# Vision transformer block with attention and a soft mixture-of-experts feed-forward

A Trainium2 kernel in raw Bass, and a series of changes to it. Each change is traced through the code, then its result is given.

The kernel embeds patches, runs layer norm and 64-token attention, then sends the normalised tokens through 32 experts of 32 slots each in eight groups of four. Each engine runs its own instruction stream: on all but the sync engine a staggered `wave` over four 128-token tiles first, then on every engine `groups`, whose body for expert e issues `f1(e + 1)` and `f2(e)` on PE. Expert weights are loaded into four slots of `rawA` and `rawC`, then split into high and low parts in two-deep buffers such as `w1h` and `w2s`, chosen by expert parity, so that the matmuls can sum the products of the parts. The scalar engine makes the GELU and the high parts of the weights and slot inputs, the vector engine makes both parts of the hidden values, the vector engine and Pool make the other low parts, Pool makes the dispatch weights, and the sync engine moves expert outputs into `eog` for `combine`. Counting semaphores order the engines: inside `groups` each producer adds a fixed number per expert or per group, and each consumer waits for a count that grows with the expert or group index.

## The inputs

The reference program's inputs, by name, type and shape:

~~~text
x: float32 [8, 3, 128, 128]
L0_tok_W: float32 [192, 768]
L0_tok_b: float32 [192]
L0_attn_wq: float32 [192, 192]
L0_attn_bq: float32 [192]
L0_attn_wk: float32 [192, 192]
L0_attn_bk: float32 [192]
L0_attn_wv: float32 [192, 192]
L0_attn_bv: float32 [192]
L0_attn_wo: float32 [192, 192]
L0_attn_bo: float32 [192]
L0_ffn_phi: float32 [192, 32, 32]
L0_ffn_scale: float32 [1]
L0_ffn_w1: float32 [32, 192, 768]
L0_ffn_b1: float32 [32, 768]
L0_ffn_w2: float32 [32, 768, 192]
L0_ffn_b2: float32 [32, 192]
~~~

## The kernel

This version passes the check below.

~~~python
import concourse.bass as bass
from concourse import mybir
from contextlib import ExitStack
F32 = mybir.dt.float32
F32R = mybir.dt.float32r
ALU = mybir.AluOpType
ACT = mybir.ActivationFunctionType
AX = mybir.AxisListType
P = 128
B, L, D = 8, 64, 192
DC = D - P
NT = B * L // P
PK = 6
E, S, H = 32, 32, 768
HT = H // P
ROWS = S * B
EG = 4
NG = E // EG
GC = EG * S
EO_IN = 2 * 16
LN_EPS = 1e-5
L2_EPS2 = 1e-24
SB = S // 2
def vit_block(nc, xT, wtokT, rowbias, wattnAB, wattnC, bqkAB, bqkC, phi, scale, b2, wA, wC, out):
    out_v = out.rearrange("b l d -> (b l) d").rearrange("(t p) d -> p t d", p=P)
    ctx = ExitStack()
    with ctx:
        def sb(name, shape, dt=F32):
            return ctx.enter_context(nc.sbuf_tensor(name, shape, dt))
        def sem(name):
            return ctx.enter_context(nc.semaphore(name))
        rawA = sb("rawA", [P, EG, H + HT * D + HT])
        rawC = sb("rawC", [DC, EG, H])
        w1h = sb("w1h", [P, 2, H], F32R)
        w1l = sb("w1l", [P, 2, H], F32R)
        w1c = sb("w1c", [P, 2, H], F32R)
        w2s = sb("w2s", [P, 2, HT, 2 * D], F32R)
        xABh = sb("xABh", [P, EG, ROWS], F32R)
        xABl = sb("xABl", [P, EG, ROWS], F32R)
        xCh = sb("xCh", [P, EG, ROWS], F32R)
        xCl = sb("xCl", [P, EG, ROWS], F32R)
        hf = sb("hf", [P, 2 * HT * ROWS])
        hh = sb("hh", [P, 2, HT, ROWS], F32R)
        hl = sb("hl", [P, 2, HT, ROWS], F32R)
        eol = sb("eol", [P, 2, D])
        eot = sb("eot", [P, 2, D])
        eog = sb("eog", [P, B, D])
        cws = sb("cws", [P, NT, GC])
        cwT = sb("cwT", [P, NT * P])
        dwn = sb("dwn", [P, NT, GC])
        pe_exp = sb("pe_exp", [P, NT, E * S])
        gate = sb("gate", [P, NT, E])
        gexp = sb("gexp", [P, NT, E])
        gateT = sb("gateT", [E, NT * P])
        xnp = sb("xnp", [P, B, D + DC])
        ident = sb("ident", [P, P])
        ones = sb("ones", [P, P])
        mhalf = sb("mhalf", [P, E * S // P])
        h = sb("h", [P, NT, D])
        xn = sb("xn", [P, NT, D])
        xT2 = sb("xT2", [P, 2, NT * P])
        v = sb("v", [P, NT, D])
        rb = sb("rb", [P, 3, D])
        wat = sb("wat", [P, 4, D])
        watC = sb("watC", [DC, 4, D])
        bqk = sb("bqk", [P, 2])
        bqk_c = sb("bqk_c", [DC, 2])
        phA = sb("phA", [P, E * S])
        phC = sb("phC", [DC, E * S])
        scl = sb("scl", [P, 1])
        b2s = sb("b2s", [E, D])
        st = sb("st", [P, NT, 6])
        mv = sb("mv", [P, NT, 2])
        ve = sb("ve", [P, NT])
        rstd = sb("rstd", [P, NT])
        rve = sb("rve", [P, NT])
        pw = sb("pw", [P, NT, 2])
        pwr = sb("pwr", [P, NT, 2])
        f2n = sb("f2n", [P, NT])
        pss = sb("pss", [P, E * S // P])
        pinv = sb("pinv", [P, E * S // P])
        nmx = sb("nmx", [P, NT])
        asum = sb("asum", [P, NT])
        arec = sb("arec", [P, NT])
        mE = sb("mE", [P, NT, E])
        nM = sb("nM", [P, NT])
        tE = sb("tE", [P, NT, E])
        sE = sb("sE", [P, NT, E])
        rE = sb("rE", [P, NT, E])
        uE = sb("uE", [P, NT, E])
        uS = sb("uS", [P, NT])
        ru = sb("ru", [P, NT])
        xTs = pe_exp[:, 0:3, :].rearrange("p a n -> p (a n)").rearrange("p (k t) -> p k t", k=PK)
        phsq = pe_exp[:, 3, :]
        wtk = eog[:, 0:PK, :]
        qA, kA = hf[:, 0:512], hf[:, 512:1024]
        qC, kC = hf[0:DC, 1024:1536], hf[0:DC, 1536:2048]
        yA, yC = hf[:, 2048:2560], hf[0:DC, 2560:3072]
        phsqC = hf[0:DC, 2048:3072]
        dsc = phsq.rearrange("p (c n) -> p c n", n=P)
        prob = cws
        probT = cwT
        R = ctx.enter_context(nc.psum_tensor("R", [P, 4, 512], F32))
        EO = ctx.enter_context(nc.psum_tensor("EO", [P, 2, 512], F32))
        Y = ctx.enter_context(nc.psum_tensor("Y", [P, 2, 512], F32))
        G = 3
        tok_in, bias_in, attn_in, phi_in, b2_in = (sem(n) for n in ("tok_in", "bias_in", "attn_in", "phi_in", "b2_in"))
        w1_in = [sem(f"w1_in{s}") for s in range(EG)]
        w2_in = [sem(f"w2_in{s}") for s in range(EG)]
        eo_in = [sem(f"eo_in{s}") for s in range(EG)]
        out_done = sem("out_done")
        const_up, id_up = sem("const_up"), sem("id_up")
        tok_mm, ve_up, rstd_up, xn1_up = (sem(n) for n in ("tok_mm", "ve_up", "rstd_up", "xn1_up"))
        t1_mm, x1T_up, qk_mm, v_mm, qk_up, v_up = (sem(n) for n in ("t1_mm", "x1T_up", "qk_mm", "v_mm", "qk_up", "v_up"))
        sc_mm, nmx_up, exp_up, prob_up, pT_mm, pT_up = (sem(n) for n in ("sc_mm", "nmx_up", "exp_up", "prob_up", "pT_mm", "pT_up"))
        y_mm, y_up, o_mm, h2_up, pw_up, pwr_up = (sem(n) for n in ("y_mm", "y_up", "o_mm", "h2_up", "pw_up", "pwr_up"))
        hb_up, xn2_up, t2_mm, xnT_up, xnp_up, fin_up = (sem(n) for n in ("hb_up", "xn2_up", "t2_mm", "xnT_up", "xnp_up", "fin_up"))
        phsq_up, phss_mm, phss_up, pinv_up, dsc_up, dsc_mm, phin_up = (
            sem(n) for n in ("phsq_up", "phss_mm", "phss_up", "pinv_up", "dsc_up", "dsc_mm", "phin_up"))
        lg_mm, lgm_up, lge_up, nM_up, tE_up, rE_up, gate_up, gT_mm, gT_up = (
            sem(n) for n in ("lg_mm", "lgm_up", "lge_up", "nM_up", "tE_up", "rE_up", "gate_up", "gT_mm", "gT_up"))
        link_s = sem("dve_link")
        w1_hi, w1_lo, w2_hi, w2_lo = (sem(n) for n in ("w1_hi", "w1_lo", "w2_hi", "w2_lo"))
        f1_bank, gelu_bank, h_hi, h_lo = (sem(n) for n in ("f1_bank", "gelu_bank", "h_hi", "h_lo"))
        f2_bank, eo_cp, eo_add = (sem(n) for n in ("f2_bank", "eo_cp", "eo_add"))
        cws_up, cwT_mm, cwT_up, comb = (sem(n) for n in ("cws_up", "cwT_mm", "cwT_up", "comb"))
        dwn_up = sem("dwn_up")
        sl_mm, sl_hi, sl_lo = (sem(n) for n in ("sl_mm", "sl_hi", "sl_lo"))
        block = ctx.enter_context(nc.Block())
        def wait(eng, s, value):
            if not isinstance(value, int) or value > 0:
                eng.wait_ge(s, value)
        def groups(eng, body):
            body(0, True, False)
            with eng.Fori(1, NG - 1) as j:
                body(j, False, False)
            body(NG - 1, False, True)
        def load(slot, e):
            nc.sync.dma_start(rawA[:, slot, 0:H], wA[bass.ds(e, 1), :, 0:H]).then_inc(w1_in[slot], 16)
            nc.sync.dma_start(rawC[:, slot, :], wC[bass.ds(e, 1), :, :]).then_inc(w1_in[slot], 16)
            nc.sync.dma_start(rawA[:, slot, H:], wA[bass.ds(e, 1), :, H:]).then_inc(w2_in[slot], 16)
        def slot_bank(q):
            return R[:, (G, 0, 1, 2)[q], :].rearrange("p (b n) -> p n b", b=4)
        def images(x, half):
            return x[:, :, :].rearrange("p e (s b) -> p (e s) b", b=B)[:, :, 4 * half:4 * half + 4]
        def logit_banks(t):
            return Y[:, :, :] if t % 2 == 0 else R[:, t - 1:t + 1, :]
        def wave(*stages):
            for step in range(NT + max(lag for _, lag in stages)):
                for stage, lag in stages:
                    if 0 <= step - lag < NT:
                        stage(step - lag)
        @block.sync
        def _(sp):
            sp.dma_start(phA[:, :], phi[0:P, :]).then_inc(phi_in, 16)
            sp.dma_start(phC[:, :], phi[P:D, :]).then_inc(phi_in, 16)
            sp.dma_start(wtk, wtokT).then_inc(tok_in, 16)
            for a in range(2):
                sp.dma_start(xTs[:, 3 * a:3 * a + 3, :], xT[:, 3 * a:3 * a + 3, :]).then_inc(tok_in, 16)
            sp.dma_start(rb[:, :, :], rowbias.partition_broadcast(P)).then_inc(bias_in, 16)
            sp.dma_start(scl[:, :], scale.partition_broadcast(P)).then_inc(bias_in, 16)
            sp.dma_start(wat[:, :, :], wattnAB).then_inc(attn_in, 16)
            sp.dma_start(watC[:, :, :], wattnC).then_inc(attn_in, 16)
            sp.dma_start(bqk[:, :], bqkAB).then_inc(attn_in, 16)
            sp.dma_start(bqk_c[:, :], bqkC).then_inc(attn_in, 16)
            for e in range(EG):
                load(e, e)
            sp.dma_start(b2s[:, :], b2).then_inc(b2_in, 16)
            def body(j, first, last):
                for i in range(EG):
                    e = j * EG + i
                    for r in range(2):
                        sp.wait_ge(eo_add, e * 2 + (r + 1))
                        if i == 0 and r == 0:
                            wait(sp, comb, j)
                        at = S * i + SB * r
                        sp.dma_start(eog[at:at + SB, :, :], eot[:, r, :]).then_inc(eo_in[i], 16)
                    if not last:
                        sp.wait_ge(w1_lo, e + 1)
                        sp.wait_ge(w2_lo, e + 1)
                        sp.wait_ge(gelu_bank, e * 3 + 3)
                        load(i, e + EG)
            groups(sp, body)
            for t in range(2):
                sp.wait_ge(fin_up, t + 1)
                sp.dma_start(out_v[:, 2 * t:2 * t + 2, :], xn[:, 2 * t:2 * t + 2, :]).then_inc(out_done, 16)
            sp.wait_ge(out_done, 32)
        @block.gpsimd
        def _(pool):
            nc.gpsimd.memset(ident[:, :], 0.0).then_inc(id_up, 1)
            nc.gpsimd.memset(ones[:, :], 1.0).then_inc(const_up, 1)
            nc.gpsimd.memset(mhalf[:, :], -0.5).then_inc(const_up, 1)
            pool.wait_ge(id_up, 1)
            nc.gpsimd.affine_select(out=ident[:, :], in_=ident[:, :], compare_op=ALU.not_equal, fill=1.0, base=0,
                                    pattern=[[-1, P]], channel_multiplier=1).then_inc(id_up, 1)
            nc.gpsimd.memset(prob[:, :, :], 0.0).then_inc(const_up, 1)
            nc.gpsimd.memset(xnp[:, :, :], 0.0).then_inc(const_up, 1)
            pool.wait_ge(const_up, 4)
            pool.wait_ge(phss_up, 1)
            nc.gpsimd.tensor_tensor(pinv[:, :], pss[:, :], mhalf[:, :], ALU.pow).then_inc(pinv_up, 1)
            def pow1(t):
                pool.wait_ge(ve_up, t + 1)
                nc.gpsimd.tensor_tensor(rstd[:, t:t + 1], ve[:, t:t + 1], mhalf[:, 0:1], ALU.pow).then_inc(rstd_up, 1)
            def pow2(t):
                pool.wait_ge(pw_up, t + 1)
                nc.gpsimd.tensor_tensor(pwr[:, t, :], pw[:, t, :], mhalf[:, 0:2], ALU.pow).then_inc(pwr_up, 1)
            def w2_split(e, par, slot):
                pool.wait_ge(w2_hi, e + 1)
                nc.gpsimd.tensor_tensor(w2s[:, par, :, D:2 * D],
                                        rawA[:, slot, H:H + HT * D].rearrange("p (t d) -> p t d", t=HT),
                                        w2s[:, par, :, 0:D].bitcast(F32), ALU.subtract).then_inc(w2_lo, 1)
            def spread(t):
                pool.wait_ge(xn2_up, t + 1)
                for a in range(2):
                    r = slice(L * a, L * a + L)
                    if a:
                        pool.wait_ge(xnp_up, 2 * t + a)
                    else:
                        pool.wait_ge(pwr_up, min(t + 2, NT))
                    nc.gpsimd.tensor_copy(xnp[r, 2 * t + a, 0:D], xn[r, t, :])
                    nc.gpsimd.tensor_copy(xnp[r, 2 * t + a, D:], xn[r, t, P:D]).then_inc(xnp_up, 1)
                pool.wait_ge(xnp_up, 2 * t + 2)
            wave((pow1, 0), (pow2, 3), (spread, 4))
            def experts_of(x, j, t):
                return x[:, t, bass.ds(j * EG, EG)].unsqueeze(2).broadcast_to([P, EG, S])
            def weights(dst, j, t, scales):
                return nc.gpsimd.tensor_tensor(
                    dst[:, t, :].rearrange("p (e s) -> p e s", s=S),
                    pe_exp[:, t, bass.ds(j * GC, GC)].rearrange("p (e s) -> p e s", s=S),
                    experts_of(scales, j, t), ALU.mult)
            for t in range(NT):
                pool.wait_ge(rE_up, t + 1)
                weights(dwn, 0, t, rE).then_inc(dwn_up, 1)
            w2_split(0, 0, 0)
            pool.wait_ge(gate_up, 1)
            def body(j, first, last):
                for i in range(EG):
                    if i == 0:
                        wait(pool, cwT_mm, j)
                        for t in range(NT):
                            x = weights(cws, j, t, gexp)
                        x.then_inc(cws_up, 1)
                    if i == 1 and not last:
                        pool.wait_ge(sl_mm, j * 4 + 4)
                        for t in range(NT):
                            weights(dwn, j + 1, t, rE).then_inc(dwn_up, 1)
                    if not (last and i == EG - 1):
                        w2_split(j * EG + i + 1, (i + 1) % 2, (i + 1) % EG)
            groups(pool, body)
        @block.scalar
        def _(act):
            act.wait_ge(phi_in, 32)
            nc.scalar.activation(phsq, phA[:, :], ACT.Square)
            nc.scalar.activation(phsqC, phC[:, :], ACT.Square).then_inc(phsq_up, 1)
            def w1_split(e, par, slot, grp):
                act.wait_ge(w1_in[slot], grp * 32 + 32)
                wait(act, f1_bank, (e - 2) * 3 + 3 if not isinstance(e, int) or e >= 2 else 0)
                nc.scalar.activation(w1h[:, par, :], rawA[:, slot, 0:H], ACT.Copy)
                nc.scalar.activation(w1c[0:DC, par, :], rawC[:, slot, :], ACT.Copy).then_inc(w1_hi, 1)
            def w2_split(e, par, slot, grp):
                act.wait_ge(w2_in[slot], grp * 16 + 16)
                wait(act, f2_bank, (e - 2) * 2 + 2 if not isinstance(e, int) or e >= 2 else 0)
                nc.scalar.activation(w2s[:, par, :, 0:D],
                                     rawA[:, slot, H:H + HT * D].rearrange("p (t d) -> p t d", t=HT),
                                     ACT.Copy).then_inc(w2_hi, 1)
            def gelu(n, par, slot, grp):
                act.wait_ge(w2_in[slot], grp * 16 + 16)
                wait(act, h_lo, (n - 2) * 3 + 3 if not isinstance(n, int) or n >= 2 else 0)
                for k in range(3):
                    act.wait_ge(f1_bank, n * 3 + (k + 1))
                    for m in range(2):
                        t = 2 * k + m
                        at = par * HT * ROWS + t * ROWS
                        g = nc.scalar.activation(hf[:, at:at + ROWS], R[:, k, m * ROWS:(m + 1) * ROWS], ACT.Gelu,
                                                 bias=rawA[:, slot, H + HT * D + t:H + HT * D + t + 1])
                    g.then_inc(gelu_bank, 1)
            def slots_hi(jj):
                for q in range(4):
                    x = (xABh, xCh)[q % 2]
                    act.wait_ge(sl_mm, jj * 4 + (q + 1))
                    nc.scalar.activation(images(x, q // 2), slot_bank(q), ACT.Copy).then_inc(sl_hi, 1)
            def x1T(t):
                act.wait_ge(t1_mm, t + 1)
                nc.scalar.activation(xT2[:, 0, P * t:P * t + P], EO[:, 0, 0:P], ACT.Copy)
                nc.scalar.activation(xT2[0:DC, 1, P * t:P * t + P], EO[0:DC, 0, P:2 * P], ACT.Copy).then_inc(x1T_up, 1)
            def qk(t):
                c = slice(P * t, P * t + P)
                if t == 0:
                    act.wait_ge(attn_in, 64)
                    act.wait_ge(phss_mm, 1)
                act.wait_ge(qk_mm, t + 1)
                nc.scalar.activation(qA[:, c], R[:, t, 0:P], ACT.Identity, bias=bqk[:, 0:1])
                nc.scalar.activation(qC[:, c], R[0:DC, t, P:2 * P], ACT.Identity, bias=bqk_c[:, 0:1])
                nc.scalar.activation(kA[:, c], R[:, t, 2 * P:3 * P], ACT.Identity, bias=bqk[:, 1:2])
                nc.scalar.activation(kC[:, c], R[0:DC, t, 3 * P:4 * P], ACT.Identity,
                                     bias=bqk_c[:, 1:2]).then_inc(qk_up, 1)
            def exps(t):
                act.wait_ge(nmx_up, t + 1)
                act.wait_ge(const_up, 4)
                for a in range(2):
                    r = slice(L * a, L * a + L)
                    x = nc.scalar.activation(prob[r, t, L * a:L * a + L], R[r, t, L * a:L * a + L], ACT.Exp,
                                             bias=nmx[r, t:t + 1], accum_out=asum[r, t:t + 1])
                x.then_inc(exp_up, 1)
            def pT(t):
                act.wait_ge(pT_mm, t + 1)
                nc.scalar.activation(probT[:, P * t:P * t + P], R[:, t, P:2 * P], ACT.Copy).then_inc(pT_up, 1)
            def yT(t):
                c = slice(P * t, P * t + P)
                act.wait_ge(y_mm, t + 1)
                nc.scalar.activation(yA[:, c], R[:, t, 2 * P:3 * P], ACT.Copy)
                nc.scalar.activation(yC[:, c], R[0:DC, t, 3 * P:4 * P], ACT.Copy).then_inc(y_up, 1)
            def xnT(t):
                act.wait_ge(t2_mm, t + 1)
                nc.scalar.activation(xT2[:, 0, P * t:P * t + P], EO[:, 1, 0:P], ACT.Copy)
                nc.scalar.activation(xT2[0:DC, 1, P * t:P * t + P], EO[0:DC, 1, P:2 * P], ACT.Copy).then_inc(xnT_up, 1)
            def logits(t):
                act.wait_ge(lgm_up, t + 1)
                nc.scalar.activation(pe_exp[:, t, :], pe_exp[:, t, :], ACT.Exp).then_inc(lge_up, 1)
                act.wait_ge(nM_up, t + 1)
                nc.scalar.activation(tE[:, t, :], mE[:, t, :], ACT.Exp, bias=nM[:, t:t + 1]).then_inc(tE_up, 1)
            def first_weights(t):
                (lambda: w1_split(0, 0, 0, 0), lambda: w2_split(0, 0, 0, 0), lambda: w1_split(1, 1, 1, 0),
                 lambda: None)[t]()
            wave((x1T, 0), (exps, 1), (qk, 0), (pT, 1), (yT, 1), (first_weights, 1), (xnT, 2), (logits, 2))
            nc.scalar.preload_act_table(ACT.Gelu)
            slots_hi(0)
            act.wait_ge(gT_mm, NT)
            nc.scalar.activation(gateT[:, :], EO[0:E, 0, :], ACT.Copy).then_inc(gT_up, 1)
            gelu(0, 0, 0, 0)
            def body(j, first, last):
                for i in range(EG):
                    e = j * EG + i
                    more = not (last and i == EG - 1)
                    if more:
                        gelu(e + 1, (i + 1) % 2, (i + 1) % EG, j + (i + 1) // EG)
                    if not (last and i >= EG - 2):
                        w1_split(e + 2, i % 2, (i + 2) % EG, j + (i + 2) // EG)
                    if more:
                        w2_split(e + 1, (i + 1) % 2, (i + 1) % EG, j + (i + 1) // EG)
                    for r in range(2):
                        act.wait_ge(f2_bank, e * 2 + (r + 1))
                        wait(act, eo_add, e * 2 + (r - 1))
                        nc.scalar.activation(eol[:, r, :], EO[:, r, D:2 * D], ACT.Copy).then_inc(eo_cp, 1)
                        if r == 0:
                            if i == 1:
                                act.wait_ge(cwT_mm, j + 1)
                                wait(act, comb, j)
                                nc.scalar.activation(cwT[:, :], R[:, G, :], ACT.Copy).then_inc(cwT_up, 1)
                            if i == 2 and not last:
                                slots_hi(j + 1)
            groups(act, body)
        @block.vector
        def _(dve):
            links = [0]
            def link(ins):
                links[0] += 1
                ins.then_inc(link_s, 1)
                dve.wait_ge(link_s, links[0])
            def w1_split(e, par, slot, grp):
                dve.wait_ge(w1_hi, e + 1)
                nc.vector.tensor_tensor(w1l[:, par, :], rawA[:, slot, 0:H], w1h[:, par, :].bitcast(F32), ALU.subtract)
                nc.vector.tensor_tensor(w1c[DC:P, par, :], rawC[:, slot, :], w1c[0:DC, par, :].bitcast(F32),
                                        ALU.subtract).then_inc(w1_lo, 1)
            def h_split(n, par):
                wait(dve, f2_bank, (n - 2) * 2 + 2 if not isinstance(n, int) or n >= 2 else 0)
                for k in range(3):
                    at = par * HT * ROWS + 2 * k * ROWS
                    whole = hf[:, at:at + 2 * ROWS].rearrange("p (t r) -> p t r", t=2)
                    hi = hh[:, par, 2 * k:2 * k + 2, :]
                    dve.wait_ge(gelu_bank, n * 3 + (k + 1))
                    nc.vector.tensor_copy(hi, whole).then_inc(h_hi, 1)
                    dve.wait_ge(h_hi, n * 3 + (k + 1))
                    nc.vector.tensor_tensor(hl[:, par, 2 * k:2 * k + 2, :], whole, hi.bitcast(F32),
                                            ALU.subtract).then_inc(h_lo, 1)
            def slots_lo(jj):
                for q in range(4):
                    hi, lo = ((xABh, xABl), (xCh, xCl))[q % 2]
                    dve.wait_ge(sl_hi, jj * 4 + (q + 1))
                    nc.vector.tensor_tensor(images(lo, q // 2), slot_bank(q), images(hi, q // 2).bitcast(F32),
                                            ALU.subtract).then_inc(sl_lo, 1)
            def tokens(t):
                dve.wait_ge(tok_mm, t + 1)
                link(nc.vector.tensor_tensor(h[:, t, :], R[:, t, 0:D], rb[:, 0, :], ALU.add))
                link(nc.vector.bn_stats(st[:, t, :], h[:, t, :]))
                link(nc.vector.bn_aggr(mv[:, t, :], st[:, t, :]))
                nc.vector.tensor_scalar(ve[:, t:t + 1], mv[:, t, 1:2], LN_EPS, None, ALU.add).then_inc(ve_up, 1)
            def norm1(t):
                dve.wait_ge(rstd_up, t + 1)
                nc.vector.tensor_scalar(xn[:, t, :], h[:, t, :], mv[:, t, 0:1], rstd[:, t:t + 1], ALU.subtract,
                                        ALU.mult).then_inc(xn1_up, 1)
            def hbias(t):
                dve.wait_ge(xn1_up, t + 1)
                nc.vector.tensor_tensor(h[:, t, :], h[:, t, :], rb[:, 2, :], ALU.add).then_inc(hb_up, 1)
            def vbias(t):
                dve.wait_ge(v_mm, t + 1)
                nc.vector.tensor_tensor(v[:, t, :], EO[:, 0, 2 * P:2 * P + D], rb[:, 1, :], ALU.add).then_inc(v_up, 1)
            def score_max(t):
                dve.wait_ge(sc_mm, t + 1)
                for a in range(2):
                    r = slice(L * a, L * a + L)
                    x = nc.vector.tensor_reduce(nmx[r, t:t + 1], R[r, t, L * a:L * a + L], AX.X, ALU.max, negate=True)
                x.then_inc(nmx_up, 1)
            def probs(t):
                dve.wait_ge(exp_up, t + 1)
                link(nc.vector.reciprocal(arec[:, t:t + 1], asum[:, t:t + 1]))
                nc.vector.tensor_scalar(prob[:, t, :], prob[:, t, :], arec[:, t:t + 1], None,
                                        ALU.mult).then_inc(prob_up, 1)
            def residual(t):
                dve.wait_ge(o_mm, t + 1)
                dve.wait_ge(hb_up, t + 1)
                link(nc.vector.tensor_tensor(h[:, t, :], EO[:, 1, 2 * P:2 * P + D], h[:, t, :], ALU.add))
                link(nc.vector.bn_stats(st[:, t, :], h[:, t, :]))
                link(nc.vector.bn_aggr(mv[:, t, :], st[:, t, :]))
                link(nc.vector.tensor_scalar(pw[:, t, 0:1], mv[:, t, 1:2], LN_EPS, None, ALU.add))
                link(nc.vector.reciprocal(rve[:, t:t + 1], pw[:, t, 0:1]))
                nc.vector.tensor_scalar(pw[:, t, 1:2], mv[:, t, 1:2], rve[:, t:t + 1], L2_EPS2 / D, ALU.mult,
                                        ALU.max).then_inc(pw_up, 1)
            def norm2(t):
                dve.wait_ge(pwr_up, t + 1)
                link(nc.vector.tensor_scalar(f2n[:, t:t + 1], pwr[:, t, 0:1], pwr[:, t, 1:2], float(D) ** -0.5,
                                             ALU.mult, ALU.mult))
                nc.vector.tensor_scalar(xn[:, t, :], h[:, t, :], mv[:, t, 0:1], f2n[:, t:t + 1], ALU.subtract,
                                        ALU.mult).then_inc(xn2_up, 1)
            def bc(x):
                return x.unsqueeze(2).broadcast_to([P, E, S])
            def less_max(t):
                lg = logit_banks(t).rearrange("p a (e s) -> p (a e) s", s=S)
                dve.wait_ge(lg_mm, t + 1)
                link(nc.vector.tensor_reduce(mE[:, t, :], lg, AX.X, ALU.max))
                nc.vector.tensor_tensor(pe_exp[:, t, :].rearrange("p (e s) -> p e s", s=S), lg, bc(mE[:, t, :]),
                                        ALU.subtract).then_inc(lgm_up, 1)
                nc.vector.tensor_reduce(nM[:, t:t + 1], mE[:, t, :], AX.X, ALU.max, negate=True).then_inc(nM_up, 1)
            def sums(t):
                dve.wait_ge(lge_up, t + 1)
                link(nc.vector.tensor_reduce(sE[:, t, :], pe_exp[:, t, :].rearrange("p (e s) -> p e s", s=S), AX.X,
                                             ALU.add))
                nc.vector.reciprocal(rE[:, t, :], sE[:, t, :]).then_inc(rE_up, 1)
            def phi_diagonals():
                dve.wait_ge(pinv_up, 1)
                dve.wait_ge(id_up, 2)
                for c in range(E * S // P):
                    nc.vector.tensor_scalar(dsc[:, c, :], ident[:, :], pinv[:, c:c + 1], scl[:, 0:1], ALU.mult,
                                            ALU.mult).then_inc(dsc_up, 1)
            def phi_scale():
                dve.wait_ge(dsc_mm, E * S // P)
                flat = Y[:, :, :].rearrange("p a n -> p (a n)")
                nc.vector.tensor_tensor(phA[:, :], flat, phA[:, :], ALU.mult)
                nc.vector.tensor_tensor(phC[:, :], flat[0:DC, :], phC[:, :], ALU.mult).then_inc(phin_up, 1)
            def first_weights(t):
                (lambda: None, lambda: w1_split(0, 0, 0, 0), lambda: None,
                 lambda: w1_split(1, 1, 1, 0))[t]()
            dve.wait_ge(phss_mm, 1)
            nc.vector.tensor_scalar(pss[:, :], Y[:, 0, 0:E * S // P], L2_EPS2, None, ALU.max).then_inc(phss_up, 1)
            dve.wait_ge(bias_in, 32)
            tokens(0)
            tokens(1)
            norm1(0)
            wave((lambda t: phi_diagonals() if t == 0 else None, 0),
                 (score_max, 1), (probs, 1),
                 (lambda t: tokens(t + 2) if t + 2 < NT else None, 0),
                 (lambda t: norm1(t + 1) if t + 1 < NT else None, 0),
                 (hbias, 0),
                 (vbias, 0),
                 (lambda t: phi_scale() if t == 0 else None, 0),
                 (residual, 1), (first_weights, 1), (norm2, 1), (less_max, 2), (sums, 2))
            dve.wait_ge(tE_up, NT)
            dve.wait_ge(rE_up, NT)
            link(nc.vector.tensor_tensor(uE[:, :, :], sE[:, :, :], tE[:, :, :], ALU.mult))
            link(nc.vector.tensor_reduce(uS[:, :], uE[:, :, :], AX.X, ALU.add))
            link(nc.vector.reciprocal(ru[:, :], uS[:, :]))
            rub = ru[:, :].unsqueeze(2).broadcast_to([P, NT, E])
            nc.vector.tensor_tensor(gate[:, :, :], uE[:, :, :], rub, ALU.mult)
            nc.vector.tensor_tensor(gexp[:, :, :], tE[:, :, :], rub, ALU.mult).then_inc(gate_up, 1)
            slots_lo(0)
            h_split(0, 0)
            def body(j, first, last):
                for i in range(EG):
                    e = j * EG + i
                    more = not (last and i == EG - 1)
                    if more:
                        h_split(e + 1, (i + 1) % 2)
                    if not (last and i >= EG - 2):
                        w1_split(e + 2, i % 2, (i + 2) % EG, j + (i + 2) // EG)
                    for r in range(2):
                        dve.wait_ge(eo_cp, e * 2 + (r + 1))
                        if not (first and i == 0):
                            dve.wait_ge(eo_in[(i - 1) % EG], (j + 1 if i else j) * EO_IN)
                        nc.vector.tensor_tensor(eot[:, r, :], EO[:, r, 0:D], eol[:, r, :], ALU.add).then_inc(eo_add, 1)
                        if r == 0 and i == 2 and not last:
                            slots_lo(j + 1)
            groups(dve, body)
            dve.wait_ge(comb, NG)
            for t in range(2):
                nc.vector.tensor_tensor(xn[:, 2 * t:2 * t + 2, :],
                                        Y[:, t, 0:2 * D].rearrange("p (a d) -> p a d", a=2),
                                        h[:, 2 * t:2 * t + 2, :], ALU.add).then_inc(fin_up, 1)
        @block.tensor
        def _(pe):
            mm = nc.tensor.matmul
            pe.wait_ge(phsq_up, 1)
            pe.wait_ge(const_up, 4)
            for c in range(E * S // P):
                mm(Y[:, 0, c:c + 1], phsq[:, P * c:P * c + P], ones[:, 0:1], start=True, stop=False)
                x = mm(Y[:, 0, c:c + 1], phsqC[:, P * c:P * c + P], ones[0:DC, 0:1], start=False, stop=True)
            x.then_inc(phss_mm, 1)
            def tok(t):
                for k in range(PK):
                    x = mm(R[:, t, 0:D], xTs[:, k, P * t:P * t + P], wtk[:, k, :], start=(k == 0), stop=(k == PK - 1))
                x.then_inc(tok_mm, 1)
            def transposes(bank, src, t, done):
                nc.tensor.transpose(bank[:, 0:P], src[:, t, 0:P], ident[:, :])
                nc.tensor.transpose(bank[0:DC, P:2 * P], src[:, t, P:D], ident[:, :]).then_inc(done, 1)
            def norm_rows(t):
                if t == 0:
                    pe.wait_ge(phss_up, 1)
                    for c8 in range(E * S // P):
                        pe.wait_ge(dsc_up, c8 + 1)
                        mm(Y[:, c8 // 4, P * (c8 % 4):P * (c8 % 4) + P], ones[:, :], dsc[:, c8, :],
                           start=True, stop=True).then_inc(dsc_mm, 1)
            def t1(t):
                pe.wait_ge(xn1_up, t + 1)
                wait(pe, v_up, t)
                transposes(EO[:, 0, :], xn, t, t1_mm)
            def qk(t):
                c = slice(P * t, P * t + P)
                pe.wait_ge(x1T_up, t + 1)
                pe.wait_ge(attn_in, 64)
                for w in range(2):
                    at = 2 * P * w
                    mm(R[:, t, at:at + P], wat[:, w, 0:P], xT2[:, 0, c], start=True, stop=False)
                    mm(R[:, t, at:at + P], watC[:, w, 0:P], xT2[0:DC, 1, c], start=False, stop=True)
                    mm(R[0:DC, t, at + P:at + 2 * P], wat[:, w, P:D], xT2[:, 0, c], start=True, stop=False)
                    x = mm(R[0:DC, t, at + P:at + 2 * P], watC[:, w, P:D], xT2[0:DC, 1, c], start=False, stop=True)
                x.then_inc(qk_mm, 1)
            def vv(t):
                c = slice(P * t, P * t + P)
                mm(EO[:, 0, 2 * P:2 * P + D], xT2[:, 0, c], wat[:, 2, :], start=True, stop=False)
                mm(EO[:, 0, 2 * P:2 * P + D], xT2[0:DC, 1, c], watC[:, 2, :], start=False, stop=True).then_inc(v_mm, 1)
            def scores(t):
                c = slice(P * t, P * t + P)
                pe.wait_ge(qk_up, t + 1)
                mm(R[:, t, 0:P], qA[:, c], kA[:, c], start=True, stop=False)
                mm(R[:, t, 0:P], qC[:, c], kC[:, c], start=False, stop=True).then_inc(sc_mm, 1)
            def pT(t):
                pe.wait_ge(prob_up, t + 1)
                nc.tensor.transpose(R[:, t, P:2 * P], prob[:, t, :], ident[:, :]).then_inc(pT_mm, 1)
            def yT(t):
                c = slice(P * t, P * t + P)
                pe.wait_ge(pT_up, t + 1)
                pe.wait_ge(v_up, t + 1)
                mm(R[:, t, 2 * P:3 * P], v[:, t, 0:P], probT[:, c], start=True, stop=True)
                mm(R[0:DC, t, 3 * P:4 * P], v[:, t, P:D], probT[:, c], start=True, stop=True).then_inc(y_mm, 1)
            def proj(t):
                c = slice(P * t, P * t + P)
                pe.wait_ge(y_up, t + 1)
                wait(pe, xnT_up, t)
                mm(EO[:, 1, 2 * P:2 * P + D], yA[:, c], wat[:, 3, :], start=True, stop=False)
                mm(EO[:, 1, 2 * P:2 * P + D], yC[:, c], watC[:, 3, :], start=False, stop=True).then_inc(o_mm, 1)
            def t2(t):
                pe.wait_ge(xn2_up, t + 1)
                transposes(EO[:, 1, :], xn, t, t2_mm)
            def logits(t):
                c = slice(P * t, P * t + P)
                pe.wait_ge(phin_up, 1)
                pe.wait_ge(xnT_up, t + 1)
                wait(pe, lgm_up, t - 1)
                for a in range(2):
                    bank = logit_banks(t)[:, a, :]
                    mm(bank, xT2[:, 0, c], phA[:, 512 * a:512 * a + 512], start=True, stop=False)
                    x = mm(bank, xT2[0:DC, 1, c], phC[:, 512 * a:512 * a + 512], start=False, stop=True)
                x.then_inc(lg_mm, 1)
            pe.wait_ge(tok_in, 48)
            tok(0)
            tok(1)
            wave((t1, 0), (scores, 1), (lambda t: tok(t + 2) if t + 2 < NT else None, 0), (norm_rows, 0),
                 (qk, 0), (pT, 1), (vv, 0), (t2, 2), (yT, 1), (logits, 2), (proj, 1))
            def slots(jj):
                pe.wait_ge(dwn_up, jj * NT + NT)
                for q in range(4):
                    part = (slice(0, P), slice(P, 2 * P))[q % 2]
                    if q == 0:
                        wait(pe, cwT_up, jj)
                    else:
                        wait(pe, gelu_bank, jj * 12 + (q - 3))
                    for b in range(4):
                        bi = 4 * (q // 2) + b
                        x = mm(R[:, (G, 0, 1, 2)[q], GC * b:GC * b + GC], xnp[:, bi, part],
                               dwn[:, bi // 2, :], start=True, stop=True)
                    x.then_inc(sl_mm, 1)
            def f1(n, par, slot):
                pe.wait_ge(w1_lo, n + 1)
                for k in range(3):
                    wait(pe, gelu_bank, (n - 1) * 3 + (k + 1) if not isinstance(n, int) or n >= 1 else 0)
                    for m in range(2):
                        t = 2 * k + m
                        c = slice(P * t, P * t + P)
                        o = R[:, k, m * ROWS:(m + 1) * ROWS]
                        mm(o, w1h[:, par, c], xABh[:, slot, :], start=True, stop=False)
                        mm(o, w1h[:, par, c], xABl[:, slot, :], start=False, stop=False)
                        mm(o, w1l[:, par, c], xABh[:, slot, :], start=False, stop=False)
                        mm(o, w1c[:, par, c], xCh[:, slot, :], start=False, stop=False)
                        x = mm(o, w1c[:, par, c], xCl[:, slot, :], start=False, stop=True)
                    x.then_inc(f1_bank, 1)
            def f2(e, par, r):
                if r == 0:
                    pe.wait_ge(h_lo, e * 3 + 3)
                    pe.wait_ge(w2_lo, e + 1)
                wait(pe, eo_add, e * 2 + (r - 1))
                for t in range(HT):
                    rows = slice(P * r, P * r + P)
                    mm(EO[:, r, 0:2 * D], hh[:, par, t, rows], w2s[:, par, t, :], start=(t == 0), stop=False)
                    x = mm(EO[:, r, 0:D], hl[:, par, t, rows], w2s[:, par, t, 0:D], start=False, stop=(t == HT - 1))
                x.then_inc(f2_bank, 1)
            def combine(j, last):
                for i in range(EG):
                    pe.wait_ge(eo_in[i], j * EO_IN + EO_IN)
                pe.wait_ge(cwT_up, j + 1)
                for b in range(B):
                    half, at = L * (b % 2), D * ((b // 2) % 2)
                    x = mm(Y[half:half + L, b // 4, at:at + D], cwT[:, L * b:L * b + L], eog[:, b, :],
                           start=False, stop=last, skip_group_check=True)
                x.then_inc(comb, 1)
            pe.wait_ge(xnp_up, B)
            pe.wait_ge(lgm_up, NT)
            slots(0)
            pe.wait_ge(gate_up, 1)
            for t in range(NT):
                nc.tensor.transpose(EO[0:E, 0, P * t:P * t + P], gate[:, t, :], ident[:, :]).then_inc(gT_mm, 1)
            pe.wait_ge(sl_lo, 4)
            f1(0, 0, 0)
            pe.wait_ge(gT_up, 1)
            pe.wait_ge(b2_in, 16)
            for t in range(NT):
                mm(Y[:, t // 2, D * (t % 2):D * (t % 2) + D], gateT[:, P * t:P * t + P], b2s[:, :],
                   start=(t % 2 == 0), stop=False, skip_group_check=True)
            def body(j, first, last):
                for i in range(EG):
                    e = j * EG + i
                    if not (last and i == EG - 1):
                        if i == EG - 1:
                            pe.wait_ge(sl_lo, j * 4 + 8)
                        f1(e + 1, (i + 1) % 2, (i + 1) % EG)
                    f2(e, i % 2, 0)
                    if i == 0 and not first:
                        combine(j - 1, False)
                    if i == 1:
                        pe.wait_ge(cws_up, j + 1)
                        pe.wait_ge(sl_lo, j * 4 + 4)
                        for t in range(NT):
                            x = nc.tensor.transpose(R[:, G, P * t:P * t + P], cws[:, t, :], ident[:, :])
                        x.then_inc(cwT_mm, 1)
                    if i == 2 and not last:
                        slots(j + 1)
                    f2(e, i % 2, 1)
            groups(pe, body)
            combine(NG - 1, True)
_INS = ["xT", "wtokT", "rowbias", "wattnAB", "wattnC", "bqkAB", "bqkC", "phi", "scale", "b2", "wA", "wC"]
def kernel(**inputs):
    import numpy as np
    import concourse.bacc as bacc
    from concourse.bass_utils import run_bass_kernel_spmd
    def t(name):
        return np.asarray(inputs[name])
    x = t("x").reshape(B, 3, L, 2, P).transpose(4, 1, 3, 0, 2).reshape(P, PK, B * L)
    wtok = t("L0_tok_W").T.reshape(PK, P, D).transpose(1, 0, 2)
    attn = np.stack([t(f"L0_attn_w{c}").T for c in "qkvo"], axis=1)
    bqk = np.stack([t("L0_attn_bq"), t("L0_attn_bk")], axis=1)
    w1, b1, w2 = t("L0_ffn_w1"), t("L0_ffn_b1"), t("L0_ffn_w2")
    w2p = w2.reshape(E, HT, P, D).transpose(0, 2, 1, 3).reshape(E, P, HT * D)
    b1p = b1.reshape(E, HT, P).transpose(0, 2, 1)
    arrays = {
        "xT": x,
        "wtokT": wtok,
        "rowbias": np.stack([t("L0_tok_b"), t("L0_attn_bv"), t("L0_attn_bo")]),
        "wattnAB": attn[:P],
        "wattnC": attn[P:],
        "bqkAB": bqk[:P],
        "bqkC": bqk[P:],
        "phi": t("L0_ffn_phi").reshape(D, E * S),
        "scale": t("L0_ffn_scale"),
        "b2": t("L0_ffn_b2"),
        "wA": np.concatenate([w1[:, :P, :], w2p, b1p], axis=2),
        "wC": w1[:, P:, :],
    }
    arrays = {k: np.ascontiguousarray(a) for k, a in arrays.items()}
    nc = bacc.Bacc("TRN2", target_bir_lowering=False, num_devices=1)
    args = [nc.dram_tensor(f"{k}_dram", arrays[k].shape, mybir.dt.from_np(arrays[k].dtype), kind="ExternalInput").ap()
            for k in _INS]
    args.append(nc.dram_tensor("out_dram", (B, L, D), F32, kind="ExternalOutput").ap())
    vit_block(nc, *args)
    r = run_bass_kernel_spmd(nc, [{f"{k}_dram": arrays[k] for k in _INS}], core_ids=[0])
    return r.results[0]["out_dram"]
~~~

## The check

Each version is built for the chip and then run in the instruction-level simulator with its race detector on. The run must end, and the outputs must be finite and agree with the reference within bounds. A version can fail by a data race (a PSUM bank conflict among them), a semaphore race, a deadlock, NaN or inf, wrong values, a read of memory that it has not written, or a refusal by the build. The simulator fills memory that was never written with NaN and refuses most reads of bytes that still belong to an earlier tile.

## Change 1, to the kernel above

~~~diff
--- before.py
+++ after.py
@@ -231,10 +231,9 @@
             for t in range(NT):
                 pool.wait_ge(rE_up, t + 1)
                 weights(dwn, 0, t, rE).then_inc(dwn_up, 1)
-            w2_split(0, 0, 0)
             pool.wait_ge(gate_up, 1)
             def body(j, first, last):
-                for i in range(EG):
+                for i in range(2):
                     if i == 0:
                         wait(pool, cwT_mm, j)
                         for t in range(NT):
~~~

The change drops Pool's `w2_split(0, 0, 0)` before its loop and shortens the Pool body's inner loop from `range(EG)` to `range(2)`. Two things are to be checked: whether `w2_lo` still reaches `e + 1` for every expert that `f2` and the sync engine's reloads wait on, and whether `w2s[:, par, :, D:2 * D]` holds the low part of the right expert at each `f2`.

Pool's body now calls `w2_split(j * EG + i + 1, (i + 1) % 2, (i + 1) % EG)` for `i` 0 and 1 only: experts 4j+1 and 4j+2, two increments of `w2_lo` per group and 16 in all, while `f2` asks for `e + 1`, up to 32. The first increment belongs to expert 1, so `pe.wait_ge(w2_lo, e + 1)` at e = 0 is met by another expert's split.

`f2(0, 0, 0)` then reads `w2s[:, par, t, :]` with par 0, all 384 columns. Columns 0:D hold the scalar engine's copy of expert 0. Columns D:2D of par 0 are first written by Pool's split of expert 2, which waits `w2_hi` ≥ 3. The scalar engine's copy for expert 2 waits `f2_bank` ≥ 2, which both halves of `f2(0)` raise. The write can only follow the read, so `f2(0)` reads `w2s` bytes that were never written.

The short count is a second fault: `f2(2)` needs `w2_lo` ≥ 3, and the next split, expert 5, sits behind `f2_bank` ≥ 8. That stall would come two experts after the read.

Verdict: it reads memory that it has not written, or goes out of bounds.

Result: the version read memory that it had not written, or went out of bounds.

~~~text
RuntimeError: Attempt to read data for sbuf tensor w2s (id: 11) accessed memory that's partially uninitialized
~~~

## Change 2, to the kernel above

~~~diff
--- before.py
+++ after.py
@@ -121,7 +121,7 @@
             sem(n) for n in ("lg_mm", "lgm_up", "lge_up", "nM_up", "tE_up", "rE_up", "gate_up", "gT_mm", "gT_up"))
         link_s = sem("dve_link")
         w1_hi, w1_lo, w2_hi, w2_lo = (sem(n) for n in ("w1_hi", "w1_lo", "w2_hi", "w2_lo"))
-        f1_bank, gelu_bank, h_hi, h_lo = (sem(n) for n in ("f1_bank", "gelu_bank", "h_hi", "h_lo"))
+        f1_bank, gelu_bank, h_hi, h_hi1, h_lo = (sem(n) for n in ("f1_bank", "gelu_bank", "h_hi", "h_hi1", "h_lo"))
         f2_bank, eo_cp, eo_add = (sem(n) for n in ("f2_bank", "eo_cp", "eo_add"))
         cws_up, cwT_mm, cwT_up, comb = (sem(n) for n in ("cws_up", "cwT_mm", "cwT_up", "comb"))
         dwn_up = sem("dwn_up")
@@ -204,11 +204,6 @@
             def pow2(t):
                 pool.wait_ge(pw_up, t + 1)
                 nc.gpsimd.tensor_tensor(pwr[:, t, :], pw[:, t, :], mhalf[:, 0:2], ALU.pow).then_inc(pwr_up, 1)
-            def w2_split(e, par, slot):
-                pool.wait_ge(w2_hi, e + 1)
-                nc.gpsimd.tensor_tensor(w2s[:, par, :, D:2 * D],
-                                        rawA[:, slot, H:H + HT * D].rearrange("p (t d) -> p t d", t=HT),
-                                        w2s[:, par, :, 0:D].bitcast(F32), ALU.subtract).then_inc(w2_lo, 1)
             def spread(t):
                 pool.wait_ge(xn2_up, t + 1)
                 for a in range(2):
@@ -231,10 +226,9 @@
             for t in range(NT):
                 pool.wait_ge(rE_up, t + 1)
                 weights(dwn, 0, t, rE).then_inc(dwn_up, 1)
-            w2_split(0, 0, 0)
             pool.wait_ge(gate_up, 1)
             def body(j, first, last):
-                for i in range(EG):
+                for i in range(2):
                     if i == 0:
                         wait(pool, cwT_mm, j)
                         for t in range(NT):
@@ -244,8 +238,6 @@
                         pool.wait_ge(sl_mm, j * 4 + 4)
                         for t in range(NT):
                             weights(dwn, j + 1, t, rE).then_inc(dwn_up, 1)
-                    if not (last and i == EG - 1):
-                        w2_split(j * EG + i + 1, (i + 1) % 2, (i + 1) % EG)
             groups(pool, body)
         @block.scalar
         def _(act):
@@ -362,6 +354,11 @@
                 nc.vector.tensor_tensor(w1l[:, par, :], rawA[:, slot, 0:H], w1h[:, par, :].bitcast(F32), ALU.subtract)
                 nc.vector.tensor_tensor(w1c[DC:P, par, :], rawC[:, slot, :], w1c[0:DC, par, :].bitcast(F32),
                                         ALU.subtract).then_inc(w1_lo, 1)
+            def w2_split(e, par, slot, grp):
+                dve.wait_ge(w2_hi, e + 1)
+                nc.vector.tensor_tensor(w2s[:, par, :, D:2 * D],
+                                        rawA[:, slot, H:H + HT * D].rearrange("p (t d) -> p t d", t=HT),
+                                        w2s[:, par, :, 0:D].bitcast(F32), ALU.subtract).then_inc(w2_lo, 1)
             def h_split(n, par):
                 wait(dve, f2_bank, (n - 2) * 2 + 2 if not isinstance(n, int) or n >= 2 else 0)
                 for k in range(3):
@@ -448,7 +445,7 @@
                 nc.vector.tensor_tensor(phA[:, :], flat, phA[:, :], ALU.mult)
                 nc.vector.tensor_tensor(phC[:, :], flat[0:DC, :], phC[:, :], ALU.mult).then_inc(phin_up, 1)
             def first_weights(t):
-                (lambda: None, lambda: w1_split(0, 0, 0, 0), lambda: None,
+                (lambda: None, lambda: w1_split(0, 0, 0, 0), lambda: w2_split(0, 0, 0, 0),
                  lambda: w1_split(1, 1, 1, 0))[t]()
             dve.wait_ge(phss_mm, 1)
             nc.vector.tensor_scalar(pss[:, :], Y[:, 0, 0:E * S // P], L2_EPS2, None, ALU.max).then_inc(phss_up, 1)
@@ -482,6 +479,8 @@
                         h_split(e + 1, (i + 1) % 2)
                     if not (last and i >= EG - 2):
                         w1_split(e + 2, i % 2, (i + 2) % EG, j + (i + 2) // EG)
+                    if more:
+                        w2_split(e + 1, (i + 1) % 2, (i + 1) % EG, j + (i + 1) // EG)
                     for r in range(2):
                         dve.wait_ge(eo_cp, e * 2 + (r + 1))
                         if not (first and i == 0):
~~~

The change moves `w2_split` from Pool to the vector engine, shortens Pool's inner loop to `range(2)`, and declares a semaphore `h_hi1`. Two things are to be checked: whether the vector engine's wait on `w2_hi` in `w2_split` closes no cycle through `f2_bank`, `eo_cp` and `eo_add`, and whether `w2_lo` rises once per expert, the first included, before `f2` and the reloads need it.

In body e the vector engine's `w2_split` for expert e+1 waits `w2_hi` ≥ e+2. The scalar engine raises that in its own body e, after `gelu` for e+1, `w1_split` for e+2 (any reload for it needs `eo_add` ≥ 2e-2, from vector body e-2) and a wait for `f2_bank` ≥ 2e, which both halves of `f2(e-1)` supply in PE's body e-1. That `f2` needs `h_lo` ≥ 3e, `w2_lo` ≥ e and `eo_add` ≥ 2e-2, all raised in vector body e-2. The `gelu` needs `f1(e+1)`, hence `w1_lo` ≥ e+2 from vector body e-1. The wait on `eo_cp` ≥ 2e+1 stands after the split, and every edge leads to an earlier vector body, so no circle closes.

`first_weights(2)` splits expert 0 at wave step 3; the scalar copy it needs is issued at step 2. Bodies 0 to 30 split e+1, giving 32 increments in expert order. Expert e's split lies in body e-1, before `f2(e)` and the reload ask for `e + 1`. The parity half that the split of e+1 overwrites was last read by `f2(e-1)`, which `f2_bank` ≥ 2e, awaited before `w2_hi` rises, has ended. Pool's `range(2)` keeps both `weights` blocks, at `i` 0 and 1.

Verdict: it passes the check.

Result: the version passed the check.

## Change 3, on top of change 2

~~~diff
--- before.py
+++ after.py
@@ -69,6 +69,7 @@
         phC = sb("phC", [DC, E * S])
         scl = sb("scl", [P, 1])
         b2s = sb("b2s", [E, D])
+        dsc = sb("dsc", [P, E * S // P, P])
         st = sb("st", [P, NT, 6])
         mv = sb("mv", [P, NT, 2])
         ve = sb("ve", [P, NT])
@@ -97,7 +98,6 @@
         qC, kC = hf[0:DC, 1024:1536], hf[0:DC, 1536:2048]
         yA, yC = hf[:, 2048:2560], hf[0:DC, 2560:3072]
         phsqC = hf[0:DC, 2048:3072]
-        dsc = phsq.rearrange("p (c n) -> p c n", n=P)
         prob = cws
         probT = cwT
         R = ctx.enter_context(nc.psum_tensor("R", [P, 4, 512], F32))
@@ -110,7 +110,7 @@
         eo_in = [sem(f"eo_in{s}") for s in range(EG)]
         out_done = sem("out_done")
         const_up, id_up = sem("const_up"), sem("id_up")
-        tok_mm, ve_up, rstd_up, xn1_up = (sem(n) for n in ("tok_mm", "ve_up", "rstd_up", "xn1_up"))
+        tok_mm, h_up, ve_up, rstd_up, xn1_up = (sem(n) for n in ("tok_mm", "h_up", "ve_up", "rstd_up", "xn1_up"))
         t1_mm, x1T_up, qk_mm, v_mm, qk_up, v_up = (sem(n) for n in ("t1_mm", "x1T_up", "qk_mm", "v_mm", "qk_up", "v_up"))
         sc_mm, nmx_up, exp_up, prob_up, pT_mm, pT_up = (sem(n) for n in ("sc_mm", "nmx_up", "exp_up", "prob_up", "pT_mm", "pT_up"))
         y_mm, y_up, o_mm, h2_up, pw_up, pwr_up = (sem(n) for n in ("y_mm", "y_up", "o_mm", "h2_up", "pw_up", "pwr_up"))
@@ -121,7 +121,7 @@
             sem(n) for n in ("lg_mm", "lgm_up", "lge_up", "nM_up", "tE_up", "rE_up", "gate_up", "gT_mm", "gT_up"))
         link_s = sem("dve_link")
         w1_hi, w1_lo, w2_hi, w2_lo = (sem(n) for n in ("w1_hi", "w1_lo", "w2_hi", "w2_lo"))
-        f1_bank, gelu_bank, h_hi, h_hi1, h_lo = (sem(n) for n in ("f1_bank", "gelu_bank", "h_hi", "h_hi1", "h_lo"))
+        f1_bank, gelu_bank, h_hi, h_lo = (sem(n) for n in ("f1_bank", "gelu_bank", "h_hi", "h_lo"))
         f2_bank, eo_cp, eo_add = (sem(n) for n in ("f2_bank", "eo_cp", "eo_add"))
         cws_up, cwT_mm, cwT_up, comb = (sem(n) for n in ("cws_up", "cwT_mm", "cwT_up", "comb"))
         dwn_up = sem("dwn_up")
@@ -135,10 +135,10 @@
             with eng.Fori(1, NG - 1) as j:
                 body(j, False, False)
             body(NG - 1, False, True)
-        def load(slot, e):
-            nc.sync.dma_start(rawA[:, slot, 0:H], wA[bass.ds(e, 1), :, 0:H]).then_inc(w1_in[slot], 16)
-            nc.sync.dma_start(rawC[:, slot, :], wC[bass.ds(e, 1), :, :]).then_inc(w1_in[slot], 16)
-            nc.sync.dma_start(rawA[:, slot, H:], wA[bass.ds(e, 1), :, H:]).then_inc(w2_in[slot], 16)
+        def load(eng, slot, e):
+            eng.dma_start(rawA[:, slot, 0:H], wA[bass.ds(e, 1), :, 0:H]).then_inc(w1_in[slot], 16)
+            eng.dma_start(rawC[:, slot, :], wC[bass.ds(e, 1), :, :]).then_inc(w1_in[slot], 16)
+            eng.dma_start(rawA[:, slot, H:], wA[bass.ds(e, 1), :, H:]).then_inc(w2_in[slot], 16)
         def slot_bank(q):
             return R[:, (G, 0, 1, 2)[q], :].rearrange("p (b n) -> p n b", b=4)
         def images(x, half):
@@ -164,7 +164,7 @@
             sp.dma_start(bqk[:, :], bqkAB).then_inc(attn_in, 16)
             sp.dma_start(bqk_c[:, :], bqkC).then_inc(attn_in, 16)
             for e in range(EG):
-                load(e, e)
+                load(sp, e, e)
             sp.dma_start(b2s[:, :], b2).then_inc(b2_in, 16)
             def body(j, first, last):
                 for i in range(EG):
@@ -175,11 +175,6 @@
                             wait(sp, comb, j)
                         at = S * i + SB * r
                         sp.dma_start(eog[at:at + SB, :, :], eot[:, r, :]).then_inc(eo_in[i], 16)
-                    if not last:
-                        sp.wait_ge(w1_lo, e + 1)
-                        sp.wait_ge(w2_lo, e + 1)
-                        sp.wait_ge(gelu_bank, e * 3 + 3)
-                        load(i, e + EG)
             groups(sp, body)
             for t in range(2):
                 sp.wait_ge(fin_up, t + 1)
@@ -228,7 +223,8 @@
                 weights(dwn, 0, t, rE).then_inc(dwn_up, 1)
             pool.wait_ge(gate_up, 1)
             def body(j, first, last):
-                for i in range(2):
+                for i in range(EG):
+                    e = j * EG + i
                     if i == 0:
                         wait(pool, cwT_mm, j)
                         for t in range(NT):
@@ -238,6 +234,11 @@
                         pool.wait_ge(sl_mm, j * 4 + 4)
                         for t in range(NT):
                             weights(dwn, j + 1, t, rE).then_inc(dwn_up, 1)
+                    if not last:
+                        pool.wait_ge(w1_lo, e + 1)
+                        pool.wait_ge(w2_lo, e + 1)
+                        pool.wait_ge(gelu_bank, e * 3 + 3)
+                        load(nc.gpsimd, i, e + EG)
             groups(pool, body)
         @block.scalar
         def _(act):
~~~

The change gives `dsc` its own SBUF tensor, moves the in-loop `load` calls from the sync queue to Pool's, and swaps the declaration of `h_hi1` for `h_up`. Two things are to be checked: whether all SBUF tensors, with `dsc` added, fit in a partition, and whether Pool's waits on `w1_lo`, `w2_lo` and `gelu_bank` can be met without work Pool issues later.

`dsc = sb("dsc", [P, E * S // P, P])` takes 8·128·4 = 4096 B per partition. Declared before it, `rawA` takes 30816 B, `rawC` 12288, the three `w1` buffers 18432, `w2s` 18432, the four slot images 16384, `hf`, `hh` and `hl` 36864, `pe_exp` 16384, and the tensors from `eol` to `b2s`, `pe_exp` aside, 58420: together 208020 B. A tensor on fewer partitions still reserves its bytes on all 128. With `dsc` and the 368 B from `st` to `arec` the sum is 212484.

The Trainium skill, "SBUF — State Buffer", gives 224 KiB less 16 KiB of descriptor scratch, about 212,800 B. That leaves about 300 B before any padding, and `mE` needs 4·32·4 = 512. Allocation fails at `mE`.

Pool's waits for expert e take `w1_lo` from vector body e-2, `w2_lo` from body e-1 and `gelu_bank` from scalar body e-1. Those bodies need only Pool work issued earlier: `cws_up`, `dwn_up` and earlier reloads. That order is sound, but the build stops first.

Verdict: the build refuses it.

Result: the version was refused by the build.

~~~text
AssertionError: ran out of SBUF while allocating tensor mE (dt.float32[128, 4, 32]); need 512B, have 176B (base=229168, top=229344)
  line 691, in kernel: vit_block(nc, *args)
  line 86, in vit_block: mE = sb("mE", [P, NT, E])
  line 29, in sb: return ctx.enter_context(nc.sbuf_tensor(name, shape, dt))
~~~

## Change 4, on top of change 2

~~~diff
--- before.py
+++ after.py
@@ -121,7 +121,7 @@
             sem(n) for n in ("lg_mm", "lgm_up", "lge_up", "nM_up", "tE_up", "rE_up", "gate_up", "gT_mm", "gT_up"))
         link_s = sem("dve_link")
         w1_hi, w1_lo, w2_hi, w2_lo = (sem(n) for n in ("w1_hi", "w1_lo", "w2_hi", "w2_lo"))
-        f1_bank, gelu_bank, h_hi, h_hi1, h_lo = (sem(n) for n in ("f1_bank", "gelu_bank", "h_hi", "h_hi1", "h_lo"))
+        f1_bank, gelu_bank, h_hi, h_lo = (sem(n) for n in ("f1_bank", "gelu_bank", "h_hi", "h_lo"))
         f2_bank, eo_cp, eo_add = (sem(n) for n in ("f2_bank", "eo_cp", "eo_add"))
         cws_up, cwT_mm, cwT_up, comb = (sem(n) for n in ("cws_up", "cwT_mm", "cwT_up", "comb"))
         dwn_up = sem("dwn_up")
@@ -350,8 +350,9 @@
                 ins.then_inc(link_s, 1)
                 dve.wait_ge(link_s, links[0])
             def w1_split(e, par, slot, grp):
-                dve.wait_ge(w1_hi, e + 1)
+                dve.wait_ge(w1_hi, e * 2 + 1)
                 nc.vector.tensor_tensor(w1l[:, par, :], rawA[:, slot, 0:H], w1h[:, par, :].bitcast(F32), ALU.subtract)
+                dve.wait_ge(w1_hi, e * 2 + 2)
                 nc.vector.tensor_tensor(w1c[DC:P, par, :], rawC[:, slot, :], w1c[0:DC, par, :].bitcast(F32),
                                         ALU.subtract).then_inc(w1_lo, 1)
             def w2_split(e, par, slot, grp):
~~~

The change makes the vector engine's `w1_split` wait on `w1_hi` twice, at `e * 2 + 1` and `e * 2 + 2`, and drops the declaration of `h_hi1`. Two things are to be checked: whether the scalar engine's `w1_split` raises `w1_hi` twice per expert, and whether `w1_lo` reaches `e + 1` for each expert that `f1` and the sync engine's reloads wait on.

The scalar engine's `w1_split` issues two activations, and `.then_inc(w1_hi, 1)` hangs on the second alone, so each expert adds 1. The vector engine's `w1_split(0, 0, 0, 0)`, called from `first_weights(1)` in wave step 2, passes `w1_hi` ≥ 1 and then waits for 2. Only the scalar engine's `w1_split(1, 1, 1, 0)` supplies the second increment.

`w1_lo` is attached after that second wait, so it stays 0. The scalar engine calls `w1_split(1, 1, 1, 0)` from `first_weights(2)` in step 3, behind step 2's `logits(0)`, which waits `lgm_up` ≥ 1. `lgm_up` is raised by `less_max(0)`, which the vector engine issues in step 2 after `first_weights(1)`: the list reads `(first_weights, 1), (norm2, 1), (less_max, 2)`.

Both queues are strict FIFO (the Trainium skill, "PSUM — Partial Sum Buffer"). The circle is closed: vector holds at `w1_hi` 1 of 2, the scalar increment stands behind `lgm_up` 0 of 1, and `less_max(0)` stands behind the vector wait. `f1(0)`, needing `w1_lo` ≥ 1, never starts.

Verdict: it deadlocks.

Result: the version deadlocked.

~~~text
DeadlockException: Deadlock detected!
simulate(): machine quiescent with 22 timeline(s) still parked — deadlock:
  core 0 I-1150: parked on SemWait { wait: SyncWait { sync_type: semaphore, id: 165, ant_name: Some("w1_hi"), wait_mode: sem_ge_imm, wait_value: Some(2), wait_reg: None }, receive_overhead_ns: 7 }
  core 0 I-1152: parked on DeviceAcquire { device: Engine { engine: DVE, component: WAIT_STAGE }, role: OTHER, parts: DeviceParts { mask: 65535, mode: 0 } }
  core 0 I-1154: parked on DeviceAcquire { device: Engine { engine: DVE, component: WAIT_STAGE }, role: OTHER, parts: DeviceParts { mask: 65535, mode: 0 } }
  core 0 I-1156: parked on DeviceAcquire { device: Engine { engine: DVE, component: WAIT_STAGE }, role: OTHER, parts: DeviceParts { mask: 65535, mode: 0 } }
[cut]
~~~

## Change 5, on top of change 2

~~~diff
--- before.py
+++ after.py
@@ -98,6 +98,9 @@
         yA, yC = hf[:, 2048:2560], hf[0:DC, 2560:3072]
         phsqC = hf[0:DC, 2048:3072]
         dsc = phsq.rearrange("p (c n) -> p c n", n=P)
+        phAh, phAl = (hh[:, a, 0:4, :].rearrange("p t r -> p (t r)") for a in range(2))
+        phCs = hl[:, 0, 0:4, :].rearrange("p t r -> p (t r)")
+        uABh, uABl, uCh, uCl = (x[:, 0:2, :].rearrange("p a r -> p (a r)") for x in (xABh, xABl, xCh, xCl))
         prob = cws
         probT = cwT
         R = ctx.enter_context(nc.psum_tensor("R", [P, 4, 512], F32))
@@ -117,6 +120,7 @@
         hb_up, xn2_up, t2_mm, xnT_up, xnp_up, fin_up = (sem(n) for n in ("hb_up", "xn2_up", "t2_mm", "xnT_up", "xnp_up", "fin_up"))
         phsq_up, phss_mm, phss_up, pinv_up, dsc_up, dsc_mm, phin_up = (
             sem(n) for n in ("phsq_up", "phss_mm", "phss_up", "pinv_up", "dsc_up", "dsc_mm", "phin_up"))
+        phh_up, phl_up, xnh_up = (sem(n) for n in ("phh_up", "phl_up", "xnh_up"))
         lg_mm, lgm_up, lge_up, nM_up, tE_up, rE_up, gate_up, gT_mm, gT_up = (
             sem(n) for n in ("lg_mm", "lgm_up", "lge_up", "nM_up", "tE_up", "rE_up", "gate_up", "gT_mm", "gT_up"))
         link_s = sem("dve_link")
@@ -139,6 +143,9 @@
             nc.sync.dma_start(rawA[:, slot, 0:H], wA[bass.ds(e, 1), :, 0:H]).then_inc(w1_in[slot], 16)
             nc.sync.dma_start(rawC[:, slot, :], wC[bass.ds(e, 1), :, :]).then_inc(w1_in[slot], 16)
             nc.sync.dma_start(rawA[:, slot, H:], wA[bass.ds(e, 1), :, H:]).then_inc(w2_in[slot], 16)
+        def hidden(par, k):
+            at = (par * HT + 2 * k) * ROWS
+            return hf[:, at:at + 2 * ROWS].rearrange("p (t r) -> p t r", t=2)
         def slot_bank(q):
             return R[:, (G, 0, 1, 2)[q], :].rearrange("p (b n) -> p n b", b=4)
         def images(x, half):
@@ -475,11 +482,11 @@
                 for i in range(EG):
                     e = j * EG + i
                     more = not (last and i == EG - 1)
-                    if more:
-                        h_split(e + 1, (i + 1) % 2)
                     if not (last and i >= EG - 2):
                         w1_split(e + 2, i % 2, (i + 2) % EG, j + (i + 2) // EG)
                     if more:
+                        h_split(e + 1, (i + 1) % 2)
+                    if more and i != 2:
                         w2_split(e + 1, (i + 1) % 2, (i + 1) % EG, j + (i + 1) // EG)
                     for r in range(2):
                         dve.wait_ge(eo_cp, e * 2 + (r + 1))
~~~

The change adds aliases, three semaphores and a `hidden` helper, puts `w1_split` before `h_split` in the vector body, and guards its `w2_split` with `i != 2`. Two things are to be checked: whether `w2_lo` still rises once for every expert that `f2` and the reloads wait on, and whether `w1_split`'s wait on `w1_hi` can be met before `h_split(e + 1, ...)` has run.

`first_weights(2)` splits expert 0, and the body splits e+1 only under `if more and i != 2:`, so bodies 2, 6, 10 and so on add nothing to `w2_lo`. Experts 0, 1, 2 and 4 bring it to 4 by body 3; bodies 4 and 5 split experts 5 and 6 and bring it to 6. `f2(6, 0, 0)` needs 7. Vector body 6 skips its split and waits `eo_cp` ≥ 13; the next increment lies in body 7. The scalar engine raises `eo_cp` to 13 after `f2_bank` ≥ 13, which `f2(6, 0, 0)` itself raises. PE waits for vector at 6 of 7, vector for scalar at 12 of 13, and scalar for PE at 12 of 13.

A second fault is that `f2(3)` multiplies by expert 1's low half, left in parity 1. No wait notices it, and values are compared only when a run ends.

`w1_split` for e+2 waits on scalar work behind `gelu` for e+1, which needs `h_lo` ≥ 3e from vector body e-2. `h_split` for e+1 is not needed, so that reordering holds. The run stops at expert 6.

Verdict: it deadlocks.

Result: the version deadlocked.

~~~text
DeadlockException: Deadlock detected!
simulate(): machine quiescent with 5 timeline(s) still parked — deadlock:
  Core 0: PE waits for DVE, DVE waits for ACT, ACT waits for PE.
  The program has branches, so an instruction said to be still to come may never run.
  Core 0: PE is stuck at I-2904 (FusedRegOps, just before kernel.py:618): w2_lo (Sem171) is 6 and must be >= 7. DVE I-1420 (TensorTensor, kernel.py:366) adds 1 on each pass of its loop, and DVE is stuck in that loop at I-1510; 4 more instructions would add to it.
  Core 0: DVE is stuck at I-1510 (EventSemaphore, just before kernel.py:495): eo_cp (Sem178) is 12 and must be >= 13. ACT I-791 (Activation, kernel.py:343) adds 1 on each pass of its loop, and ACT is stuck in that loop at I-882; 15 more instructions would add to it.
[cut]
~~~
